# A change to a kernel

A Trainium2 kernel in raw Bass. Each change is traced through the code before it is run; then its result is given, and at the end why.

## The inputs

From the reference program:

~~~python
kernel_name = 'mk_decoder_postln_d4_seqx_r8_3918d8'
~~~

The reference program's inputs, by name, type and shape:

~~~text
x: float32 [8, 128, 256]
ctx_2048: float32 [8, 128, 256]
mask_BxS2_bk0: bool [8, 128]
L0_attn_w_qkv: float32 [3072, 256]
L0_attn_w_proj: float32 [256, 2048]
L0_xattn_Wq: float32 [512, 256]
L0_xattn_Wk: float32 [256, 64]
L0_xattn_Wv: float32 [256, 64]
L0_xattn_Wsk: float32 [256, 64]
L0_xattn_Wsv: float32 [256, 64]
L0_xattn_Wo: float32 [256, 256]
L0_ffn_weight: float32 [256, 256]
L0_ffn_lora_A: float32 [8, 16, 256]
L0_ffn_lora_B: float32 [8, 256, 16]
L0_ffn_router_w: float32 [8, 256]
L1_attn_Wq: float32 [256, 2048]
L1_attn_Wk: float32 [256, 2048]
L1_attn_Wv: float32 [256, 2048]
L1_attn_Wo: float32 [2048, 256]
L1_attn_lambda_init: float32 [16]
L1_xattn_gamma: float32 []
L1_ffn_gate_w: float32 [32, 256]
L1_ffn_Wg: float32 [32, 256, 96]
L1_ffn_Wu: float32 [32, 256, 96]
L1_ffn_Wd: float32 [32, 96, 256]
L1_ffn_cWg: float32 [16, 256, 128]
L1_ffn_cWu: float32 [16, 256, 128]
L1_ffn_cWd: float32 [16, 128, 256]
L2_attn_Wq: float32 [256, 256]
L2_attn_bq: float32 [256]
L2_attn_Wk: float32 [256, 256]
L2_attn_bk: float32 [256]
L2_attn_Wv: float32 [256, 256]
L2_attn_bv: float32 [256]
L2_attn_Wo: float32 [256, 256]
L2_attn_bo: float32 [256]
L2_xattn_w: float32 [256]
L2_xattn_u: float32 [256]
L2_ffn_Wg: float32 [16, 256]
L2_ffn_W1: float32 [16, 176, 256]
L2_ffn_W2: float32 [16, 256, 176]
L2_ffn_W3: float32 [16, 176, 256]
L2_ffn_W1s: float32 [352, 256]
L2_ffn_W2s: float32 [256, 352]
L2_ffn_W3s: float32 [352, 256]
L3_attn_in_proj_w: float32 [256, 1024]
L3_attn_conv_w: float32 [512, 1, 4]
L3_attn_conv_b: float32 [512]
L3_attn_x_proj_w: float32 [512, 160]
L3_attn_dt_proj_w: float32 [128, 512]
L3_attn_dt_proj_b: float32 [512]
L3_attn_out_proj_w: float32 [512, 256]
L3_attn_A_log: float32 [512, 16]
L3_attn_D_param: float32 [512]
L3_ffn_gate_w: float32 [8, 256]
L3_ffn_w1: float32 [8, 128, 256]
L3_ffn_w2: float32 [8, 256, 128]
L3_ffn_w3: float32 [8, 128, 256]
L3_ffn_sw1: float32 [128, 256]
L3_ffn_sw2: float32 [256, 128]
L3_ffn_sw3: float32 [128, 256]
~~~

## The kernel

This version passes the check below. Parts that the changes do not touch are left out, as marked.

~~~python
from collections import namedtuple
from contextlib import ExitStack
import numpy as np
import concourse.bass as bass
from concourse import mybir
F32 = mybir.dt.float32
F32R = mybir.dt.float32r
BF16 = mybir.dt.bfloat16
U16 = mybir.dt.uint16
U8 = mybir.dt.uint8
ALU = mybir.AluOpType
ACT = mybir.ActivationFunctionType
# ... lines 13 to 35 left out
NSEL = 24 + 32 + 25
def bits(a):
    return (np.ascontiguousarray(a, np.float32).view(np.uint32) >> 16).astype(np.uint16)
def constants():
# ... lines 40 to 59 left out
    al = np.zeros((128, 8, 512), np.float32)
# ... lines 61 to 68 left out
    sel = np.zeros((128, NSEL, 128), np.float32)
# ... lines 70 to 90 left out
class Signal:
    def __init__(self, sem, base):
        self.sem, self.base = sem, base
    def at(self, n):
        return self.sem, (self.base + n if n > 0 else 0)
class Engine:
    def __init__(self, e, sem):
        self.e, self.sem, self.n, self.seen = e, sem, 0, {}
    def wait_ge(self, sem, value):
        if value > self.seen.get(sem, 0):
            self.seen[sem] = value
            self.e.wait_ge(sem, value)
    def up(self):
        self.n += 1
        return 1
    def settle(self):
        self.wait_ge(self.sem, self.n)
    def mm(self, o, l, r, start, stop):
        return self.e.matmul(o, l, r, start=start, stop=stop, skip_group_check=True)
    def act(self, o, i, f, bias=0.0, scale=1.0):
        return self.e.activation(o, i, f, bias=bias, scale=scale)
    def tt(self, o, a, b, op):
        return self.e.tensor_tensor(o, a, b, op)
    def ts(self, o, a, s1, op0, s2=None, op1=None):
        if op1 is None:
            return self.e.tensor_scalar(o, a, s1, None, op0)
        return self.e.tensor_scalar(o, a, s1, s2, op0, op1)
    def st3(self, o, a, s, b, op0, op1):
        return self.e.scalar_tensor_tensor(out=o, in0=a, scalar=s, in1=b, op0=op0, op1=op1)
    def red(self, o, i, op, negate=None):
        return self.e.tensor_reduce(o, i, AX, op, negate=negate)
    def scan(self, o, a, b, initial, op0, op1):
        return self.e.tensor_tensor_scan(o, a, b, initial, op0, op1)
def build(nc, A, out):
    with ExitStack() as ctx:
        def sb(name, shape, dt=F32):
            return ctx.enter_context(nc.sbuf_tensor(name, shape, dt))
        def sem(name):
            return ctx.enter_context(nc.semaphore(name))
        X = sb("X", [128, 8, 256])
# ... lines 131 to 137 left out
        CR = sb("CR", [128, NSEL * 128], BF16)
# ... lines 139 to 146 left out
        with nc.sbuf_tensor("R1", [128, 12288], F32R) as R1:
            pass
        with nc.sbuf_tensor("R2", [128, 7168], F32R) as R2:
            with nc.sbuf_tensor("AR2", [128, 5120], F32) as AR2:
                pass
        banks = [ctx.enter_context(nc.psum_tensor(f"ps{i}", [128, 512], F32))[:, :] for i in range(8)]
        class Room:
            def __init__(self, *regions):
                self.left = [[t, 0, size] for t, size in regions]
            def take(self, n, dt=F32):
                w = n if dt != BF16 else (n + 1) // 2
                for r in self.left:
                    if r[1] + w <= r[2]:
                        a = r[0][:, r[1]:r[1] + w]
                        r[1] += w
                        return a.bitcast(dt) if dt == BF16 else a
                raise ValueError("no room")
            def ring(self, k, n):
                return [self.take(n) for _ in range(k)]
# ... lines 166 to 169 left out
        def stage(**counts):
            made = {}
            for name, n in counts.items():
                if name not in sems:
                    sems[name], sent[name] = sem("s_" + name), 0
                made[name] = Signal(sems[name], sent[name])
                sent[name] += n
            return namedtuple("Stage", made)(**made)
        s_own = {n: sem("s_own_" + n) for n in ("pe", "dve", "act", "pool", "sp")}
        s_x, s_c, s_n, s_y, s_al, s_sel, s_m, s_out = (sem("s_" + n) for n in ("x", "c", "n", "y", "al", "sel", "m", "out"))
        s_w = [sem(f"s_w{i}") for i in range(3)]
# ... lines 181 to 187 stand in the diff
        def cfc(n):
            return cf[:, CF[n][0]:CF[n][1]]
        def cbc(n):
            return cb[:, CB[n][0]:CB[n][1]]
        ident = cfc("id")
        identb = cbc("idb")
        alibi = CR[:, 0:8192].bitcast(F32).rearrange("p (g n) -> p g n", g=8)
        sel = CR[:, :].rearrange("p (i f) -> p i f", f=128)
        def tp(e, o, i):
            n = i.shape[0]
            return e.e.transpose(o, i, ident[0:n, 0:n])
# ... lines 199 to 202 left out
        def four(i):
            return slice(512 * i, 512 * (i + 1))
        def tok(b):
            return slice(128 * b, 128 * (b + 1))
        first_chunk = {}
        sizes = []
        for l in range(12):
            first_chunk[l] = len(sizes)
# ... lines 211 to 216 left out
        N = stage(added=96, aggr=96, rstd=96, normed=96, xturned=88, xt=88)
# ... lines 218 to 229 left out
        def dve_add(e, l, b, src, base=None, scalar=None):
            y = Y[:, b, :]
            need_x(e, l, b)
            if scalar is None:
                e.tt(y, src, X[:, b, :] if base is None else base, ALU.add).then_inc(N.added.sem, 1)
            else:
                e.st3(y, src, scalar, X[:, b, :], ALU.mult, ALU.add).then_inc(N.added.sem, 1)
# ... lines 237 to 240 left out
        def pool_rstd(e, l, b):
            e.wait_ge(*N.aggr.at(8 * l + b + 1))
            e.ts(rs[:, b:b + 1], mv[:, b, 1:2], 1e-5, ALU.add).then_inc(e.sem, e.up())
            e.settle()
            e.tt(rs[:, b:b + 1], rs[:, b:b + 1], half[:, b:b + 1], ALU.pow).then_inc(N.rstd.sem, 1)
        def dve_norm(e, l, b):
            e.wait_ge(*N.rstd.at(8 * l + b + 1))
            e.ts(X[:, b, :], Y[:, b, :], mv[:, b, 0:1], ALU.subtract, rs[:, b:b + 1], ALU.mult).then_inc(N.normed.sem, 1)
        def pe_turn_state(e, l, b):
# ... lines 250 to 252 left out
            tp(e, banks[7][:, 128:256], X[:, b, 128:256]).then_inc(N.xturned.sem, 1)
        def act_copy_state(e, l, b):
            e.wait_ge(*N.xturned.at(8 * l + b + 1))
            e.e.copy(XT[:, :, tok(b)], banks[7][:, 0:256].rearrange("p (c n) -> p c n", c=2)).then_inc(N.xt.sem, 1)
        class Halves:
            def __init__(self, l, T, hi, lo):
                self.l, self.T = l, T
                self.hi = hi.rearrange("p (c n) -> p c n", c=2)
                self.lo = lo.rearrange("p (c n) -> p c n", c=2)
            def act(self, e):
                need_room(e, self.l)
                for b in range(8):
                    need_xt(e, self.l, b)
                    e.e.copy(self.hi[:, :, tok(b)], XT[:, :, tok(b)]).then_inc(self.T.xh.sem, 1)
# ... lines 267 to 278 left out
        def pe_turn(e, E, T, n=4):
# ... lines 280 to 282 left out
        class GroupedAttention:
            def __init__(self, l):
                self.l = l
                room = Room((AR0, 11312), (AR2, 5120))
                rounded = Room((R2, 7168))
# ... lines 288 to 322 left out
            def products(g):
                heads = [("q", 0), ("q", 1)] + ([("k", 0)] if g % 2 == 0 else [])
                some = [(x, g, h, n) for n in range(2) for x, h in heads]
# ... lines 326 to 335 left out
            def parts(self, g):
# ... lines 337 to 340 left out
                some = [(wa[:, :, 256 * hf:256 * hf + 256], 0, first)]
# ... lines 342 to 347 left out
            def bank(self, job):
                return banks[self.place[job] % 2]
# ... lines 350 to 353 left out
            def pe_job(self, e, job):
# ... lines 355 to 372 left out
                else:
# ... lines 374 to 378 left out
                    wh, wl = self.half(self.WH, o, size), self.half(self.WL, o, size)
# ... lines 380 to 475 left out
            def act_split(self, e, g):
                T = self.T
                for src, o, part in self.parts(g):
                    e.wait_ge(*loaded(first_chunk[self.l] + g // 2))
                    if g:
                        e.wait_ge(*T.worked.at(self.place[self.products(g - 1)[-1]] + 1))
                    e.e.copy(self.half(self.WH, o, 2 * src.shape[2]), src).then_inc(T.wh.sem, 1)
# ... lines 483 to 550 left out
        class WindowAttention:
            def __init__(self, l):
# ... lines 553 to 555 left out
                rounded = Room((R1, 12288))
# ... lines 557 to 864 left out
        class DifferenceAttention:
            def __init__(self, l):
                self.l = l
                room = Room((AR0, 11312), (AR2, 5120))
                rounded = Room((R2, 7168))
# ... lines 870 to 903 left out
            def products(g):
                some = [(x, g, h, n) for n in range(2) for x in "qk" for h in range(2)]
# ... lines 906 to 919 left out
            def bank(self, job):
                return banks[self.place[job] % 2]
# ... lines 922 to 925 left out
            def pe_job(self, e, job):
                T, k = self.T, self.bank(job)
                self.need_bank(e, job)
                xh, xl = self.X.hi, self.X.lo
# ... lines 930 to 935 left out
                elif job[0] == "v":
# ... lines 937 to 939 left out
                    wh, wl = self.part(self.WH, 2), self.part(self.WL, 2)
# ... lines 941 to 945 left out
                else:
# ... lines 947 to 950 left out
                    wh, wl = self.part(self.WH, i), self.part(self.WL, i)
# ... lines 952 to 1064 left out
            def act_split(self, e, g):
                T = self.T
                for i, src in enumerate(self.parts(g)):
                    e.wait_ge(*loaded(first_chunk[self.l] + g // 2))
                    if g:
                        e.wait_ge(*T.worked.at(self.place[self.products(g - 1)[-1]] + 1))
                    e.e.copy(self.part(self.WH, i), src).then_inc(T.wh.sem, 1)
# ... lines 1072 to 1133 left out
        class Routing:
            def __init__(self, l, room, E, k):
                self.l, self.E, self.k = l, E, k
                def three_d(n):
                    return room.take(8 * n).rearrange("p (b e) -> p b e", b=8)
                self.lg, self.pad, self.mk, self.ex = three_d(E), three_d(E + 8), three_d(E), three_d(E)
                self.top, self.cut = three_d(8), three_d(8)
                self.m, self.s, self.s2 = room.take(8), room.take(8), room.take(8)
            def pe(self, e, wr, done):
                E = self.E
                need_room(e, self.l)
                e.wait_ge(s_c, 48)
                for b in range(8):
                    need_xt(e, self.l, b)
                    e.mm(banks[0][:, E * b:E * (b + 1)], XT[:, 0, tok(b)], wr[:, 0:E], True, False)
                    t = e.mm(banks[0][:, E * b:E * (b + 1)], XT[:, 1, tok(b)], wr[:, E:2 * E], False, True)
                t.then_inc(done.sem, 1)
# ... lines 1151 to 1189 left out
        class Lora:
            def __init__(self, l):
                self.l = l
                room = plain()
                self.R = Routing(l, room, 8, 2)
                self.a, self.at = room.ring(2, 128), room.ring(2, 128)
                w = chunk(first_chunk[l])
                self.wb = w[:, 0:512].rearrange("p (c n) -> p c n", c=2)
                self.wa = w[:, 512:768].rearrange("p (c n) -> p c n", c=2)
                self.wl, self.wr = w[:, 768:1024], w[:, 1024:1040]
                self.T = stage(logits=1, lessmax=1, lexped=1, ranked=8, weighted=8, turned=8, copied=8, wout=8)
                released[first_chunk[l]] = self.T.wout.at(8)
# ... lines 1202 to 1248 left out
            def act(self, e):
                T, l = self.T, self.l
                self.R.act_exp(e, T.lessmax, T.lexped)
                for i in range(11):
                    if 0 <= i - 2 < 8:
                        b = i - 2
                        e.wait_ge(*T.turned.at(b + 1))
                        e.wait_ge(*T.wout.at(b - 1))
                        e.e.copy(self.at[b % 2], banks[3][:, 0:128]).then_inc(T.copied.sem, 1)
                    if i >= 3:
                        act_copy_state(e, l, i - 3)
# ... lines 1260 to 1262 left out
        class ColumnAttention:
            def __init__(self, l):
                self.l = l
                room = plain()
                self.KB = room.ring(2, 2048)
                self.v4 = room.take(2 * 64 * 17).rearrange("p (c b e) -> p c b e", c=2, b=64)
                self.E, self.P = room.ring(4, 512), room.ring(3, 512)
                self.m = room.ring(4, 4)
                self.rc, self.ox = room.ring(2, 16), room.ring(2, 256)
                self.T = stage(ones=1, vplaced=2, keyed=8, scored=64, softed=64, exped=64, turned=64, copied=64, valued=64,
                               divided=8, upright=8)
            def pe(self, e):
                T, l = self.T, self.l
                need_room(e, l)
                for i in range(71):
# ... lines 1278 to 1292 left out
                    if 0 <= i - 2 < 64:
# ... lines 1294 to 1296 left out
                        pe_turn(e, self.E[j % 4], banks[3 + j % 2]).then_inc(T.turned.sem, 1)
                    if i < 64:
# ... lines 1299 to 1303 left out
                        e.mm(banks[i % 3], X[:, b, tok(qc)], self.KB[b % 2][:, four(hp)], True, True).then_inc(T.scored.sem, 1)
                    if i % 8 == 4 and i >= 12:
# ... lines 1306 to 1309 left out
                        tp(e, banks[7][:, 128:256], self.ox[b % 2][:, 128:256]).then_inc(T.upright.sem, 1)
                    if i % 8 == 6 and i >= 14:
                        pe_turn_state(e, l, i // 8 - 1)
            def dve(self, e):
                T, l = self.T, self.l
                need_room(e, l)
                for i in range(71):
                    b = i // 8 - 1
                    if i % 8 == 4 and i >= 12:
# ... lines 1319 to 1323 left out
                        e.ts(rc, rc, smc("gam"), ALU.mult).then_inc(e.sem, e.up())
                        e.settle()
                        e.wait_ge(*T.upright.at(b - 1))
                        e.tt(ox.rearrange("p (n d) -> p n d", n=16), o3[:, :, 0:16],
                             rc.unsqueeze(2).broadcast_to([128, 16, 16]), ALU.mult).then_inc(T.divided.sem, 1)
# ... lines 1329 to 1333 left out
                    if i < 64:
                        e.wait_ge(*T.scored.at(i + 1))
                        e.wait_ge(*T.turned.at(i - 3))
                        dve_soft(e, banks[i % 3], self.E[i % 4], self.m[i % 4], 2, 256, T.softed)
            def act(self, e):
                T, l = self.T, self.l
                e.wait_ge(*T.ones.at(1))
                for c in range(2):
                    e.e.copy(self.v4[:, c, :, 0:16], CT[:, c, :].rearrange("p (b d) -> p b d", d=16)).then_inc(T.vplaced.sem, 1)
                for i in range(71):
                    if 0 <= i - 2 < 64:
                        j = i - 2
                        e.wait_ge(*T.turned.at(j + 1))
                        e.wait_ge(*T.valued.at(j - 2))
                        e.e.copy(self.P[j % 3], banks[3 + j % 2]).then_inc(T.copied.sem, 1)
# ... lines 1349 to 1353 left out
            def pool(self, e):
# ... lines 1355 to 1357 left out
                for b in range(8):
                    e.wait_ge(s_y, 32)
                    e.wait_ge(*T.scored.at(8 * (b - 1)))
                    e.tt(self.KB[b % 2].rearrange("p (h n) -> p h n", h=8), CX[:, b, :].unsqueeze(1).broadcast_to([128, 8, 256]),
                         cfc("bm16").unsqueeze(2).broadcast_to([128, 8, 256]), ALU.mult).then_inc(T.keyed.sem, 1)
                    if b >= 2:
# ... lines 1364 to 1530 stand in the diff
            def pool(self, e):
# ... lines 1532 to 1557 stand in the diff
                e.settle()
                R.dve_top(e, self.clamped)
                R.dve_less_max(e, T.lessmax)
                e.wait_ge(*T.lexped.at(1))
                R.dve_mask(e)
                e.red(R.s, R.ex, ALU.add).then_inc(e.sem, e.up())
# ... lines 1564 to 1592 stand in the diff
                R.dve_logits(e, T.logits)
                R.dve_top(e, R.lg)
                R.dve_less_max(e, T.lessmax)
                e.wait_ge(*T.lexped.at(1))
                R.dve_share(e, R.s)
# ... lines 1598 to 1622 stand in the diff
                R.dve_logits(e, T.logits)
                e.ts(self.clamped, R.lg, CLAMP, ALU.min).then_inc(T.lessmax.sem, 1)
                e.wait_ge(*T.lessmax.at(1))
                R.dve_top(e, self.clamped)
                e.wait_ge(*T.lexped.at(1))
                e.ts(R.ex, R.ex, 1.0, ALU.add).then_inc(e.sem, e.up())
                e.settle()
                e.e.reciprocal(R.ex, R.ex).then_inc(e.sem, e.up())
# ... lines 1631 to 1644 stand in the diff
                self.l = l
                room = plain()
                w = chunk(first_chunk[l])
                self.ws = [w[:, 512 * i:512 * (i + 1)].rearrange("p (c n) -> p c n", c=2) for i in range(6)]
                self.q3 = room.take(2048).rearrange("p (c n) -> p c n", c=2)
                self.k3 = room.take(2048).rearrange("p (c n) -> p c n", c=2)
                self.v4 = room.take(8 * 16 * 17).rearrange("p (b h e) -> p b h e", b=8, h=16)
                self.tmp, self.KB = room.ring(4, 512), room.ring(4, 1024)
                self.E, self.P = room.ring(4, 512), room.ring(3, 512)
                self.m, self.rc = room.ring(4, 4), room.ring(2, 16)
                self.ox, self.oT = room.ring(2, 256), room.ring(2, 256)
                self.T = stage(ones=1, made=24, taken=24, roped=8, keyed=16, scored=32, softed=32, exped=32, turned=32,
                               copied=32, valued=32, divided=8, upright=8, lifted=8, biased=8, wout=8)
                released[first_chunk[l]] = self.T.wout.at(8)
            def made(self, n, x, c2, rot):
                return 12 * n + 4 * x + 2 * c2 + rot
            def pe(self, e):
                T, l = self.T, self.l
                need_room(e, l)
                e.wait_ge(*loaded(first_chunk[l]))
                for n in range(2):
                    for b in range(4 * n, 4 * n + 4):
                        need_xt(e, l, b)
                    for x in range(2):
                        for c2 in range(2):
                            for rot in range(2):
                                m = self.made(n, x, c2, rot)
                                wx = self.ws[2 * x + rot]
                                e.wait_ge(*T.taken.at(m - 1))
                                e.mm(banks[m % 2], wx[:, 0, tok(c2)], XT[:, 0, four(n)], True, False)
                                e.mm(banks[m % 2], wx[:, 1, tok(c2)], XT[:, 1, four(n)], False, True).then_inc(T.made.sem, 1)
# ... lines 1676 to 1681 left out
                for i in range(41):
# ... lines 1683 to 1694 left out
                    if 0 <= i - 3 < 32:
# ... lines 1696 to 1698 left out
                        pe_turn(e, self.E[j % 4], banks[(4, 6)[j % 2]]).then_inc(T.turned.sem, 1)
# ... lines 1700 to 1814 left out
        class WeightedKeyValues:
            def __init__(self, l):
# ... lines 1817 to 1921 left out
        class Mamba:
            def __init__(self, l):
# ... lines 1924 to 1957 left out
                self.T = stage(minusA=1, zeros=1, tapped=1, cleared=1, diagonal=1, made=8, filled=8, raised=6, summed4=2,
                               silued=8, xproj=8, squared=8, summed=8, pow=8, scaled8=8, turned8=8, split8=8, parts=2,
# ... lines 1960 to 1998 left out
            def pe_spread(self, e, q):
                T, n = self.T, q // 16
                e.wait_ge(*T.parts.at(n + 1))
                e.wait_ge(*T.Ccopied.at((q + 1) // 2))
                e.wait_ge(*T.Ctaken.at(q // 2))
                e.wait_ge(s_sel, 16)
                e.mm(banks[6], sel[0:96, 40 + q % 16, :], self.hi[n][0:96, :], True, True).then_inc(T.spreadC.sem, 1)
# ... lines 2006 to 2266 left out
                e.act(self.nA, smc("al"), ACT.Exp).then_inc(T.minusA.sem, 1)
# ... lines 2268 to 2333 left out
            def pool_parts(self, e, n):
                T, hi, mid, r = self.T, self.hi[n], self.mid, self.bcT
# ... lines 2336 to 2382 left out
        class MemoryAttention:
            def __init__(self, l):
                self.l = l
                room = plain()
                self.m8 = room.take(1024, BF16).bitcast(U8)[:, 0:1024]
                self.MF, self.MN, self.any = room.take(1024), room.take(1024), room.take(8)
                self.E, self.P = room.ring(2, 512), room.ring(2, 512)
                self.m, self.r = room.ring(2, 4), room.ring(2, 4)
                self.T = stage(scored=2, softed=2, exped=2, turned=2, copied=2, valued=8)
# ... lines 2392 to 2414 left out
            def dve(self, e):
# ... lines 2416 to 2419 left out
                e.ts(self.MN, self.MF, -1.0, ALU.add, 1e30, ALU.mult).then_inc(e.sem, e.up())
                e.red(self.any, self.MF.rearrange("p (b m) -> p b m", b=8), ALU.max).then_inc(e.sem, e.up())
                e.settle()
                for n in range(2):
# ... lines 2424 to 2426 left out
                    e.st3(E, banks[n], 0.0625, self.MF[:, four(n)], ALU.mult, ALU.mult).then_inc(e.sem, e.up())
                    e.settle()
                    e.tt(E, E, self.MN[:, four(n)], ALU.add).then_inc(e.sem, e.up())
                    e.settle()
                    e.red(m, e3, ALU.max).then_inc(e.sem, e.up())
                    e.settle()
                    e.tt(e3, e3, m.unsqueeze(2).broadcast_to([128, 4, 128]), ALU.subtract).then_inc(T.softed.sem, 1)
                    e.wait_ge(*T.exped.at(n + 1))
                    e.red(r, e3, ALU.add).then_inc(e.sem, e.up())
# ... lines 2436 to 2448 left out
            def act(self, e):
                T, l = self.T, self.l
                for n in range(2):
                    e.wait_ge(*T.softed.at(n + 1))
                    e.act(self.E[n], self.E[n], ACT.Exp).then_inc(T.exped.sem, 1)
                    e.wait_ge(*T.turned.at(n + 1))
                    e.e.copy(self.P[n], banks[4 + n]).then_inc(T.copied.sem, 1)
# ... lines 2456 to 2462 left out
        layers = [GroupedAttention(0), WindowAttention(1), Lora(2), DifferenceAttention(3), ColumnAttention(4),
# ... lines 2464 to 2466 left out
        for n in sizes:
            starts.append(starts[-1] + 128 * n)
        with nc.Block() as block:
            @block.sync
            def _(raw):
                e = Engine(raw, s_own["sp"])
                def weights(k):
# ... lines 2474 to 2479 stand in the diff
                e.e.dma_start(sm[:, :], A["small"]).then_inc(s_c, 16)
                e.e.dma_start(cf[:, :], A["cf"]).then_inc(s_c, 16)
                e.e.dma_start(X[:, :, :], A["xN"]).then_inc(s_n, 16)
                e.e.dma_start(CX[:, :, :], A["cN"]).then_inc(s_y, 16)
                e.e.dma_start(CT[:, :, :], A["cT"]).then_inc(s_y, 16)
                e.e.dma_start(alibi, A["alibi"]).then_inc(s_al, 16)
                for k in range(1, 5):
                    weights(k)
                layers[1].sp(e)
                weights(5)
# ... lines 2490 to 2500 stand in the diff
                e.wait_ge(s_out, 128)
            @block.tensor
            def _(raw):
                e = Engine(raw, s_own["pe"])
                for layer in layers:
                    layer.pe(e)
            @block.vector
            def _(raw):
                e = Engine(raw, s_own["dve"])
                for layer in layers:
                    layer.dve(e)
            @block.scalar
            def _(raw):
                e = Engine(raw, s_own["act"])
                for layer in layers:
                    layer.act(e)
            @block.gpsimd
            def _(raw):
# ... lines 2519 to 2521 left out
                for layer in layers:
# ... lines 2523 to 2526 left out
def pack(inputs):
# ... lines 2528 to 2533 left out
    if 0 in LAYERS:
        wq, wp = I["L0_attn_w_qkv"], I["L0_attn_w_proj"]
        for g in range(4):
            a = kt(wq[768 * g:768 * (g + 1)].T)
            b = wp.T[512 * g:512 * (g + 1)]
            ch.append(np.concatenate([a, kt(b)], 1))
# ... lines 2540 to 2568 left out
        def up(a, s):
            z = np.zeros((3200, 256), np.float32)
            z[0:2816] = a.reshape(2816, 256)
            z[2816:3168] = s
            return z
# ... lines 2574 to 2588 left out
    def row(a):
# ... lines 2590 to 2603 left out
    cf, cb, al, sel = constants()
# ... lines 2605 to 2627 left out
~~~

## The check

Each version is built for the chip and then run in the instruction-level simulator with its race detector on. The run must end, and the outputs must be finite and agree with the reference within bounds. A version can fail by a data race, a semaphore race, a deadlock, NaN or inf, wrong values, a read of memory that it has not written, or a refusal by the build. The simulator fills memory that was never written with NaN and refuses most reads of bytes that still belong to an earlier tile.

## Change 1, to the kernel above

~~~diff
--- before.py
+++ after.py
@@ -181,7 +181,9 @@
         s_q = [sem(f"s_q{i}") for i in range(2)]
         s_k = [sem(f"s_k{i}") for i in range(2)]
         s_b = [sem(f"s_b{i}") for i in range(2)]
+        s_sh, s_table = [sem(f"s_sh{i}") for i in range(3)], sem("s_table")
         sq = nc.dram_tensor("sq", (2, 2, 16, 3, 8, 512), F32).ap()
+        shd = nc.dram_tensor("shd", (48, 1024), F32).ap()
         sk = nc.dram_tensor("sk", (2, 2, 8, 3, 8, 512), F32).ap()
         def smc(n):
             return sm[:, SM[n][0]:SM[n][1]]
@@ -1364,167 +1366,179 @@
                         pool_rstd(e, l, b - 2)
                 for b in (6, 7):
                     pool_rstd(e, l, b)
+        shares_sent, tables_sent = [0, 0, 0], [0]
+        def side_by_side(u, width):
+            some, f = [], 0
+            while f < 128:
+                x = (128 * u + f) // width
+                n = min(128 - f, width * (x + 1) - 128 * u - f)
+                some.append((x, f, n))
+                f += n
+            return some
         class Experts:
-            def __init__(self, l, count, scaled_in, spreads):
-                self.l, self.count, self.scaled_in = l, count, scaled_in
+            LAG = 2
+            def __init__(self, l, count, entries, scaled_in):
+                self.l, self.count, self.entries, self.scaled_in = l, count, entries, scaled_in
                 self.room = room = Room((AR0, 11312))
                 rounded = Room((R1, 12288))
-                self.sg, self.tb = room.ring(3, 512), room.ring(3, 512)
-                self.bs = room.ring(2, 512) if scaled_in else None
+                self.sg, self.tb = room.ring(3, 512), room.ring(4, 512)
+                self.SH, self.shT = room.ring(3, 1024), room.take(1024)
+                self.c3 = room.take(8 * entries).rearrange("p (b e) -> p b e", b=8)
                 c2 = 2 * count
-                self.T = stage(xh=8, xs=8, wh=count, wl=count, gate=c2, value=c2, share=c2, gated=c2, upped=c2, weighted=c2,
-                               rounded=c2, rest=c2, down=c2, logits=1, lessmax=1, lexped=1, shares=spreads,
-                               turned=2 * spreads, spread=spreads, shcopied=c2 if scaled_in else 0,
-                               silued=c2 if scaled_in else 0)
+                self.T = stage(xh=8, xs=8, wh=count, wl=count, gate=c2, value=c2, gated=c2, upped=c2, weighted=c2,
+                               rounded=c2, rest=c2, down=c2, logits=1, lessmax=1, lexped=1, shares=1, shturned=2,
+                               shupright=2, silued=c2 if scaled_in else 0)
                 self.X = Halves(l, self.T, rounded.take(2048), rounded.take(2048))
-                self.WH, self.WL = rounded.ring(2, 768), rounded.ring(2, 768)
-                self.AL, self.AH = rounded.ring(2, 512), rounded.ring(2, 512)
-                self.where, u = [], 0
+                self.WH, self.WL = rounded.ring(3, 768), rounded.ring(3, 768)
+                self.AL, self.AH = rounded.ring(3, 512), rounded.ring(3, 512)
+                final = range(count - 2, count)
+                self.steps = [divmod(i, 2) for i in range(c2 - 4)] + [(u, n) for n in range(2) for u in final]
+                self.at = {un: i for i, un in enumerate(self.steps)}
+                self.where = []
                 for c, n in enumerate(CHUNKS[l]):
                     self.where += [(first_chunk[l] + c, i) for i in range(n // 768)]
                     released[first_chunk[l] + c] = self.T.wl.at(len(self.where))
+                tables_sent[0] += 16
+                self.table = tables_sent[0]
+                self.spread, self.next_share = [], 0
+                for u in range(count):
+                    shares_sent[u % 3] += 16 * len(self.rows(u))
+                    self.spread.append((s_sh[u % 3], shares_sent[u % 3]))
+            def done_with(self, u):
+                return max(self.at[u, 0], self.at[u, 1]) + 1 if u >= 0 else 0
             def weights(self, u):
                 c, o = self.where[u]
                 return chunk(c)[:, 768 * o:768 * (o + 1)]
             def bank(self, i, what):
-                return banks[4 + (3 * i + ("bgu" if self.scaled_in else "gub").index(what)) % 4]
-            def three_parts(self, E):
-                room = self.room
-                return dict(E=E, hi=room.take(1024, BF16), r=room.take(512), mid=room.take(512, BF16))
-            def pe_spread(self, e, S, cw3, s):
-                T, E = self.T, S["E"]
-                e.wait_ge(*T.shares.at(s + 1))
+                return banks[4 + 2 * (i % 2) + "gu".index(what)]
+            def sp_shares(self, e, upto):
+                T = self.T
+                while self.next_share < min(upto, self.count):
+                    u = self.next_share
+                    if u == 0:
+                        e.wait_ge(*T.shupright.at(2))
+                        e.e.dma_start(shd[0:self.entries], self.shT[0:self.entries, :]).then_inc(s_table, 16)
+                        e.wait_ge(s_table, self.table)
+                    e.wait_ge(*T.weighted.at(self.done_with(u - 3)))
+                    for x, f, n in self.rows(u):
+                        e.e.dma_start(self.SH[u % 3][f:f + n, :], shd[x].partition_broadcast(n)).then_inc(self.spread[u][0], 16)
+                    self.next_share += 1
+            def pe_turn_shares(self, e):
+                T = self.T
+                e.wait_ge(*T.shares.at(1))
                 for n in range(2):
-                    if s:
-                        e.wait_ge(*T.spread.at(s))
                     for b in range(4):
-                        t = tp(e, banks[n][0:E, tok(b)], cw3[:, 4 * n + b, :])
-                    t.then_inc(T.turned.sem, 1)
-            def dve_spread(self, e, S, s):
-                T, E, hi, r, mid = self.T, S["E"], S["hi"], S["r"], S["mid"]
-                e.e.memset(hi[0:96, :], 0.0).then_inc(e.sem, e.up())
+                        t = tp(e, banks[n][0:self.entries, tok(b)], self.c3[:, 4 * n + b, :])
+                    t.then_inc(T.shturned.sem, 1)
+            def act_turn_shares(self, e):
+                T = self.T
                 for n in range(2):
-                    k, sl = banks[n], four(n)
-                    e.wait_ge(*T.turned.at(2 * s + n + 1))
-                    e.settle()
-                    e.e.tensor_copy(hi[0:E, sl], k[0:E, :]).then_inc(e.sem, e.up())
-                    e.settle()
-                    e.tt(r[0:E, :], k[0:E, :], hi[0:E, sl], ALU.subtract).then_inc(e.sem, e.up())
-                    e.settle()
-                    e.e.tensor_copy(mid[0:E, :], r[0:E, :]).then_inc(e.sem, e.up())
-                    e.settle()
-                    e.tt(r[0:E, :], r[0:E, :], mid[0:E, :], ALU.subtract).then_inc(e.sem, e.up())
-                    e.settle()
-                    e.e.tensor_copy(hi[32:32 + E, sl], mid[0:E, :]).then_inc(e.sem, e.up())
-                    t = e.e.tensor_copy(hi[64:64 + E, sl], r[0:E, :])
-                    t.then_inc(e.sem, e.up()) if n == 0 else t.then_inc(T.spread.sem, 1)
-            def pe_step(self, e, i, hi, row):
-                T = self.T
-                u, n = divmod(i, 2)
-                wh, wl = self.WH[u % 2], self.WL[u % 2]
+                    e.wait_ge(*T.shturned.at(n + 1))
+                    e.e.copy(self.shT[0:self.entries, four(n)], banks[n][0:self.entries, :]).then_inc(T.shupright.sem, 1)
+            def pe_step(self, e, i):
+                T = self.T
+                u, n = self.steps[i]
+                wh, wl = self.WH[u % 3], self.WL[u % 3]
                 xh, xl, sl = self.X.hi, self.X.lo, four(n)
-                def share():
-                    e.wait_ge(*(T.upped.at(i - 1) if self.scaled_in else T.upped.at(i)))
-                    e.wait_ge(s_sel, 16)
-                    e.wait_ge(*T.spread.at(2 if row >= 24 and self.count == 40 else 1))
-                    e.mm(self.bank(i, "b"), sel[0:96, row, :], hi[0:96, sl], True, True).then_inc(T.share.sem, 1)
-                def product(what, o, done):
+                e.wait_ge(*T.wl.at(u + 1))
+                e.wait_ge(*T.xs.at(4 * n + 4))
+                for what, o, free, done in (("g", 0, T.gated, T.gate), ("u", 256, T.upped, T.value)):
                     k = self.bank(i, what)
-                    e.wait_ge(*T.wl.at(u + 1))
-                    e.wait_ge(*T.xs.at(4 * n + 4))
+                    e.wait_ge(*free.at(i - 1))
                     three(e, k, wh[:, o:o + 128], wl[:, o:o + 128], xh[:, 0, sl], xl[:, 0, sl], True, False)
                     three(e, k, wh[:, o + 128:o + 256], wl[:, o + 128:o + 256], xh[:, 1, sl], xl[:, 1, sl], False,
                           True).then_inc(done.sem, 1)
-                if self.scaled_in:
-                    share()
-                    e.wait_ge(*T.shcopied.at(i))
-                    product("g", 0, T.gate)
-                    e.wait_ge(*T.gated.at(i))
-                    product("u", 256, T.value)
-                else:
-                    e.wait_ge(*T.weighted.at(i - 1))
-                    product("g", 0, T.gate)
-                    e.wait_ge(*T.gated.at(i))
-                    product("u", 256, T.value)
-                    share()
             def pe_down(self, e, i):
                 T = self.T
-                u, n = divmod(i, 2)
-                wh, wl = self.WH[u % 2][:, 512:768], self.WL[u % 2][:, 512:768]
-                ah, al = self.AH[i % 2], self.AL[i % 2]
+                u, n = self.steps[i]
+                wh, wl = self.WH[u % 3][:, 512:768], self.WL[u % 3][:, 512:768]
+                ah, al = self.AH[i % 3], self.AL[i % 3]
                 e.wait_ge(*T.rest.at(i + 1))
                 for j in range(4):
                     k = banks[2 * n + j // 2]
                     t = three(e, k[:, 256 * (j % 2):256 * (j % 2 + 1)], ah[:, tok(j)], al[:, tok(j)], wh, wl,
                               u == 0 and j % 2 == 0, u == self.count - 1 and j % 2 == 1)
                 t.then_inc(T.down.sem, 1)
-            def pe_run(self, e, rows):
-                for i in range(2 * self.count + 1):
-                    if i < 2 * self.count:
-                        self.pe_step(e, i, *rows(i // 2))
-                    if i:
-                        self.pe_down(e, i - 1)
+            def pe(self, e):
+                T, c2 = self.T, 2 * self.count
+                self.R.pe(e, self.router, T.logits)
+                for i in range(c2 + self.LAG):
+                    if i < c2:
+                        self.pe_step(e, i)
+                    if i == 1:
+                        self.pe_turn_shares(e)
+                    if i == self.LAG:
+                        e.wait_ge(*T.shupright.at(2))
+                    if i >= self.LAG:
+                        self.pe_down(e, i - self.LAG)
                 if self.l < 11:
                     for b in range(8):
                         pe_turn_state(e, self.l, b)
             def dve_run(self, e):
-                T = self.T
-                for i in range(2 * self.count):
-                    s, a = self.sg[i % 3], self.tb[i % 3]
-                    if self.scaled_in:
-                        q = self.bs[i % 2]
-                        e.wait_ge(*T.shcopied.at(i + 1))
-                        e.wait_ge(*T.gate.at(i + 1))
-                        e.wait_ge(*T.weighted.at(i - 2))
-                        e.tt(s, self.bank(i, "g"), q, ALU.mult).then_inc(T.gated.sem, 1)
-                        e.wait_ge(*T.value.at(i + 1))
-                        e.wait_ge(*T.rest.at(i - 2))
-                        e.tt(a, self.bank(i, "u"), q, ALU.mult).then_inc(T.upped.sem, 1)
+                T, c2 = self.T, 2 * self.count
+                for j in range(c2 + 1):
+                    if j < c2:
+                        u, n = self.steps[j]
+                        s, a, q = self.sg[j % 3], self.tb[j % 4], self.SH[u % 3][:, four(n)]
+                        if self.scaled_in:
+                            e.wait_ge(*self.spread[u])
+                            e.wait_ge(*T.gate.at(j + 1))
+                            e.wait_ge(*T.weighted.at(j - 2))
+                            e.tt(s, self.bank(j, "g"), q, ALU.mult).then_inc(T.gated.sem, 1)
+                        else:
+                            e.wait_ge(*T.gated.at(j + 1))
+                            q = s
+                        e.wait_ge(*T.value.at(j + 1))
+                        e.wait_ge(*T.rest.at(j - 3))
+                        e.wait_ge(*T.rounded.at(j - 3))
+                        e.tt(a, self.bank(j, "u"), q, ALU.mult).then_inc(T.upped.sem, 1)
+                    i = j - 1
+                    if i >= 0:
+                        u, n = self.steps[i]
+                        a = self.tb[i % 4]
                         e.wait_ge(*T.upped.at(i + 1))
-                        e.wait_ge(*T.silued.at(i + 1))
-                        e.tt(a, a, s, ALU.mult).then_inc(T.weighted.sem, 1)
-                    else:
-                        e.wait_ge(*T.gated.at(i + 1))
-                        e.wait_ge(*T.value.at(i + 1))
-                        e.wait_ge(*T.rest.at(i - 2))
-                        e.tt(a, self.bank(i, "u"), s, ALU.mult).then_inc(T.upped.sem, 1)
-                        e.wait_ge(*T.upped.at(i + 1))
-                        e.wait_ge(*T.share.at(i + 1))
-                        e.tt(a, a, self.bank(i, "b"), ALU.mult).then_inc(T.weighted.sem, 1)
-                    e.wait_ge(*T.rounded.at(i + 1))
-                    e.wait_ge(*T.down.at(i - 1))
-                    e.tt(self.AL[i % 2], a, self.AH[i % 2], ALU.subtract).then_inc(T.rest.sem, 1)
-                l, c = self.l, self.count
+                        if self.scaled_in:
+                            e.wait_ge(*T.silued.at(i + 1))
+                            e.tt(a, a, self.sg[i % 3], ALU.mult).then_inc(T.weighted.sem, 1)
+                        else:
+                            e.wait_ge(*self.spread[u])
+                            e.tt(a, a, self.SH[u % 3][:, four(n)], ALU.mult).then_inc(T.weighted.sem, 1)
+                        e.wait_ge(*T.rounded.at(i + 1))
+                        e.wait_ge(*T.down.at(i - 2))
+                        e.tt(self.AL[i % 3], a, self.AH[i % 3], ALU.subtract).then_inc(T.rest.sem, 1)
+                l = self.l
                 for b in range(9):
                     if b < 8:
-                        e.wait_ge(*T.down.at(2 * c - 1 if b < 4 else 2 * c))
+                        e.wait_ge(*T.down.at(c2 - 2 if b < 4 else c2))
                         dve_add(e, l, b, banks[b // 2][:, 256 * (b % 2):256 * (b % 2 + 1)])
                     if b:
                         dve_norm(e, l, b - 1)
             def act_split(self, e, u):
                 T = self.T
                 e.wait_ge(*loaded(self.where[u][0]))
-                e.wait_ge(*T.down.at(2 * u - 2))
-                e.e.copy(self.WH[u % 2], self.weights(u)).then_inc(T.wh.sem, 1)
+                e.wait_ge(*T.down.at(self.done_with(u - 3)))
+                e.e.copy(self.WH[u % 3], self.weights(u)).then_inc(T.wh.sem, 1)
             def act_run(self, e):
-                T = self.T
-                for i in range(2 * self.count):
-                    s, a = self.sg[i % 3], self.tb[i % 3]
-                    if i % 2 and i // 2 + 1 < self.count:
-                        self.act_split(e, i // 2 + 1)
-                    if self.scaled_in:
-                        e.wait_ge(*T.share.at(i + 1))
-                        e.wait_ge(*T.upped.at(i - 1))
-                        e.e.copy(self.bs[i % 2], self.bank(i, "b")).then_inc(T.shcopied.sem, 1)
-                        e.wait_ge(*T.gated.at(i + 1))
-                        e.act(s, s, ACT.Silu).then_inc(T.silued.sem, 1)
-                    else:
-                        e.wait_ge(*T.gate.at(i + 1))
-                        e.wait_ge(*T.upped.at(i - 2))
-                        e.act(s, self.bank(i, "g"), ACT.Silu).then_inc(T.gated.sem, 1)
-                    e.wait_ge(*T.weighted.at(i + 1))
-                    e.wait_ge(*T.down.at(i - 1))
-                    e.e.copy(self.AH[i % 2], a).then_inc(T.rounded.sem, 1)
+                T, c2 = self.T, 2 * self.count
+                for j in range(c2 + 1):
+                    if j < c2:
+                        s = self.sg[j % 3]
+                        if self.scaled_in:
+                            e.wait_ge(*T.gated.at(j + 1))
+                            e.act(s, s, ACT.Silu).then_inc(T.silued.sem, 1)
+                        else:
+                            e.wait_ge(*T.gate.at(j + 1))
+                            e.wait_ge(*T.upped.at(j - 2))
+                            e.act(s, self.bank(j, "g"), ACT.Silu).then_inc(T.gated.sem, 1)
+                    if j == 1 and not self.scaled_in:
+                        self.act_turn_shares(e)
+                    i = j - 1
+                    if i >= 0:
+                        e.wait_ge(*T.weighted.at(i + 1))
+                        e.wait_ge(*T.down.at(i - 2))
+                        e.e.copy(self.AH[i % 3], self.tb[i % 4]).then_inc(T.rounded.sem, 1)
+                    if j % 2 == 0 and 3 <= j // 2 + 1 < self.count:
+                        self.act_split(e, j // 2 + 1)
                 if self.l < 11:
                     for b in range(8):
                         act_copy_state(e, self.l, b)
@@ -1532,26 +1546,21 @@
                 T = self.T
                 for u in range(self.count):
                     e.wait_ge(*T.wh.at(u + 1))
-                    e.wait_ge(*T.down.at(2 * u - 2))
-                    e.tt(self.WL[u % 2], self.weights(u), self.WH[u % 2], ALU.subtract).then_inc(T.wl.sem, 1)
+                    e.wait_ge(*T.down.at(self.done_with(u - 3)))
+                    e.tt(self.WL[u % 3], self.weights(u), self.WH[u % 3], ALU.subtract).then_inc(T.wl.sem, 1)
                 for b in range(8):
                     pool_rstd(e, self.l, b)
         class LargeAndSmallExperts(Experts):
             def __init__(self, l):
-                super().__init__(l, 40, False, 2)
-                room = self.room
-                self.R = Routing(l, room, 32, 4)
-                self.clamped = room.take(256).rearrange("p (b e) -> p b e", b=8)
-                self.pair = room.take(128).rearrange("p (b e) -> p b e", b=8)
-                self.S1, self.S2 = self.three_parts(32), self.three_parts(16)
-            def pe(self, e):
-                R = self.R
-                R.pe(e, smc("r1"), self.T.logits)
-                self.pe_spread(e, self.S1, R.ex, 0)
-                self.pe_spread(e, self.S2, self.pair, 1)
-                self.pe_run(e, lambda u: (self.S1["hi"] if u < 24 else self.S2["hi"], u))
+                super().__init__(l, 40, 48, False)
+                self.R = Routing(l, self.room, 32, 4)
+                self.clamped = self.room.take(256).rearrange("p (b e) -> p b e", b=8)
+                self.router = smc("r1")
+            @staticmethod
+            def rows(u):
+                return side_by_side(u, 96) if u < 24 else [(8 + u, 0, 128)]
             def dve(self, e):
-                T, R = self.T, self.R
+                T, R, large, pair = self.T, self.R, self.c3[:, :, 0:32], self.c3[:, :, 32:48]
                 self.X.dve(e)
                 R.dve_logits(e, T.logits)
                 e.ts(self.clamped, R.lg, CLAMP, ALU.min).then_inc(e.sem, e.up())
@@ -1564,29 +1573,26 @@
                 e.settle()
                 e.e.reciprocal(R.s, R.s).then_inc(e.sem, e.up())
                 e.settle()
-                e.tt(R.ex, R.ex, R.s.unsqueeze(2).broadcast_to([128, 8, 32]), ALU.mult).then_inc(T.shares.sem, 1)
-                e.wait_ge(*T.shares.at(1))
-                e.red(self.pair, R.ex.rearrange("p b (e two) -> p b e two", two=2), ALU.add).then_inc(e.sem, e.up())
-                e.settle()
-                e.ts(self.pair, self.pair, 0.05, ALU.mult).then_inc(T.shares.sem, 1)
-                self.dve_spread(e, self.S1, 0)
-                self.dve_spread(e, self.S2, 1)
+                e.tt(large, R.ex, R.s.unsqueeze(2).broadcast_to([128, 8, 32]), ALU.mult).then_inc(e.sem, e.up())
+                e.settle()
+                e.red(pair, large.rearrange("p b (e two) -> p b e two", two=2), ALU.add).then_inc(e.sem, e.up())
+                e.settle()
+                e.ts(pair, pair, 0.05, ALU.mult).then_inc(T.shares.sem, 1)
                 self.dve_run(e)
             def act(self, e):
                 self.X.act(e)
-                self.act_split(e, 0)
+                for u in range(3):
+                    self.act_split(e, u)
                 self.R.act_exp(e, self.T.lessmax, self.T.lexped)
                 self.act_run(e)
         class SharedAndFourExperts(Experts):
             def __init__(self, l):
-                super().__init__(l, 25, False, 1)
+                super().__init__(l, 25, 17, False)
                 self.R = Routing(l, self.room, 16, 4)
-                self.c3 = self.room.take(8 * 17).rearrange("p (b e) -> p b e", b=8)
-                self.S = self.three_parts(17)
-            def pe(self, e):
-                self.R.pe(e, smc("r2"), self.T.logits)
-                self.pe_spread(e, self.S, self.c3, 0)
-                self.pe_run(e, lambda u: (self.S["hi"], 56 + u))
+                self.router = smc("r2")
+            @staticmethod
+            def rows(u):
+                return side_by_side(u, 176) if u < 22 else [(16, 0, 128)]
             def dve(self, e):
                 T, R = self.T, self.R
                 self.X.dve(e)
@@ -1598,25 +1604,22 @@
                 e.e.memset(self.c3[:, :, 16:17], 1.0).then_inc(e.sem, e.up())
                 e.settle()
                 e.tt(self.c3[:, :, 0:16], R.ex, R.mk, ALU.mult).then_inc(T.shares.sem, 1)
-                self.dve_spread(e, self.S, 0)
                 self.dve_run(e)
             def act(self, e):
                 self.X.act(e)
-                self.act_split(e, 0)
+                for u in range(3):
+                    self.act_split(e, u)
                 self.R.act_exp(e, self.T.lessmax, self.T.lexped)
                 self.act_run(e)
         class SharedAndTwoExperts(Experts):
             def __init__(self, l):
-                super().__init__(l, 9, True, 1)
-                room = self.room
-                self.R = Routing(l, room, 8, 2)
-                self.clamped = room.take(64).rearrange("p (b e) -> p b e", b=8)
-                self.c3 = room.take(8 * 9).rearrange("p (b e) -> p b e", b=8)
-                self.S = self.three_parts(9)
-            def pe(self, e):
-                self.R.pe(e, smc("r3"), self.T.logits)
-                self.pe_spread(e, self.S, self.c3, 0)
-                self.pe_run(e, lambda u: (self.S["hi"], 24 + u))
+                super().__init__(l, 9, 9, True)
+                self.R = Routing(l, self.room, 8, 2)
+                self.clamped = self.room.take(64).rearrange("p (b e) -> p b e", b=8)
+                self.router = smc("r3")
+            @staticmethod
+            def rows(u):
+                return [(u, 0, 128)]
             def dve(self, e):
                 T, R = self.T, self.R
                 self.X.dve(e)
@@ -1631,14 +1634,15 @@
                 e.e.memset(self.c3[:, :, 8:9], 1.0).then_inc(e.sem, e.up())
                 e.settle()
                 e.tt(self.c3[:, :, 0:8], R.ex, R.mk, ALU.mult).then_inc(T.shares.sem, 1)
-                self.dve_spread(e, self.S, 0)
                 self.dve_run(e)
             def act(self, e):
                 T = self.T
                 self.X.act(e)
-                self.act_split(e, 0)
+                for u in range(3):
+                    self.act_split(e, u)
                 e.wait_ge(*T.lessmax.at(1))
                 e.act(self.R.ex, self.R.lg, ACT.Exp, scale=-1.0).then_inc(T.lexped.sem, 1)
+                self.act_turn_shares(e)
                 self.act_run(e)
         class RotaryAttention:
             def __init__(self, l):
@@ -2474,6 +2478,11 @@
                     if k >= 3:
                         e.wait_ge(*released[k - 3])
                     e.e.dma_start(chunk(k), A["wts"][starts[k]:starts[k + 1]].rearrange("(p n) -> p n", p=128)).then_inc(s_w[k % 3], 16)
+                def released_by_shares(k):
+                    for l in (5, 8):
+                        c = k - first_chunk[l]
+                        if c >= 0:
+                            layers[l].sp_shares(e, 5 * (c + 1) + 3)
                 e.e.dma_start(XT[:, :, :], A["xT"]).then_inc(s_x, 16)
                 weights(0)
                 e.e.dma_start(cb[:, :].bitcast(U16), A["cb"]).then_inc(s_c, 16)
@@ -2490,11 +2499,14 @@
                 e.wait_ge(*layers[1].T.biased.at(64))
                 e.e.dma_start(CR[:, :].bitcast(U16), A["sel"]).then_inc(s_sel, 16)
                 for k in range(6, first_chunk[10]):
+                    released_by_shares(k - 3)
                     weights(k)
+                layers[8].sp_shares(e, 25)
                 need_room(e, 10)
                 e.e.dma_start(layers[10].m8, A["mask"].partition_broadcast(128)).then_inc(s_m, 16)
                 for k in range(first_chunk[10], len(sizes)):
                     weights(k)
+                layers[11].sp_shares(e, 9)
                 for b in range(8):
                     e.wait_ge(*N.normed.at(88 + b + 1))
                     e.e.dma_start(out[b], X[:, b, :]).then_inc(s_out, 16)
~~~

### Trace

1. The hunks in order.
   - Hunk 1: new semaphores `s_sh[0..2]` and `s_table`, and DRAM `shd` (48,1024).
   - Hunk 2, `Experts`:
     - rings of 3 for `sg`, `SH`, `WH`, `WL`, `AH`, `AL`, and of 4 for `tb`; new `shT` and `c3`.
     - a new step order, with the last two units regrouped by half, and a new assignment of banks 4..7.
     - shares go PE transpose (banks 0, 1) → ACT copy → `shd` → broadcast DMA into `SH`, replacing selector matmuls.
     - the down product lags by 2; the DVE and ACT loops are skewed by one.
   - Hunks 3 to 7: Pool waits use `done_with`; the three subclasses get `rows`, `router`, and three early splits.
   - Hunks 8 and 9: SP issues the shares between weight loads.

2. Space, largest case (40 units, 48 entries), in fp32 words. AR0: 1536 + 2048 + 3072 + 1024 + 384 = 8064; routing with E=32 adds 256+320+256+256+64+64+24 = 1240, and `clamped` 256, giving 9560 of 11312. R1: 4096 for the halves, 4608 for `WH` and `WL`, 3072 for `AH` and `AL`, giving 11776 of 12288. Both fit, and the outer allocations do not change.

3. Do the row maps cover 128 partitions correctly? Width 96, u=0: (0,0,96),(1,96,32). u=1: (1,0,64),(2,64,64). u=2: (2,0,32),(3,32,96). u=23 ends at row 3072 = 32·96. Small units use 8+u = 32..47, which are the `pair` columns. Width 176 over 22 units gives 2816 = 16·176, then row 16. Layer 11 uses rows 0..8. No row falls outside `entries`.

4. Who writes `c3`? Layer 5 writes `large`, settles, reduces into `pair`, settles, and scales with `T.shares`. Layers 8 and 11 memset the shared column, settle, then write the rest with `T.shares`. PE waits `T.shares.at(1)`, so every column exists. The transposes fill 512 columns of banks 0 and 1; ACT waits `shturned.at(n + 1)` and fills both halves of `shT`; SP waits `shupright.at(2)` before storing it. `wait_ge(s_table, self.table)` stands between the store and the broadcasts, which the Trainium skill's DMA page requires, since DMAs on one queue are not ordered.

5. Banks 0 and 1 also hold logits and later the down sums. DVE reads the logits before it signals `shares`. PE waits `shupright.at(2)` at i == 2 before the first `pe_down`. The first down in each bank starts with `u == 0 and j % 2 == 0`, while j=1 relies on cleared bits as the PSUM page describes: the start clears the whole bank's bits, and unset columns are overwritten. Regrouping the final units does not disturb this; only u=0 starts.

6. Banks 4..7: step i writes 4+2(i%2) and the next one. Before step 2, `gated.at(1)` and `upped.at(1)` cover step 0's readers. At step 79, `at(78)` covers step 77. Bank 7 is free for `pe_turn_state`, whose omitted wait precedes the printed transposes; the final adds depend on down 80, hence on the last `upped`.

7. SBUF rings. `tb[4%4]` at j=4 waits `rest.at(1)` and `rounded.at(1)`, so both readers of step 0 are done. `sg` at j=3 waits `upped.at(1)`, or `weighted.at(1)` in the scaled form. `AH[3%3]` and `AL[3%3]` wait `down.at(1)`. `WH[3%3]` and `WL` wait `down.at(done_with(0))` = 2. Unit 39 waits `done_with(36)` = 74, which is steps 72 and 73. All are exact, not one short.

8. Final order for 40 units: steps 76..79 are (38,0),(39,0),(38,1),(39,1). Does `down.at(c2 - 2)` = 78 finish the first half? Downs 0..77 include (39,0), so banks 0 and 1 are complete while PE writes 2 and 3. `act_split` for unit 39 comes at j=76, before step 77 needs `wl.at(40)`.

9. `SH` and its semaphore. Share u waits `weighted.at(done_with(u - 3))`. DVE waited `spread[u-3]` before those products, so all DMAs of u-3 have landed before u's increments begin; no wait can be met by a mixture. Across layers, `done_with` gives 0 for u<3, but SP first waits this layer's `shupright`, which follows the earlier layer's DVE work and its waits on every share. The same chain orders rewriting `shd`.

10. Start-up deadlock? Unscaled: PE runs steps 0 and 1 with no freeing wait, then needs `shares`; DVE computes them after ACT's exponential, which precedes `act_run`. ACT does gates 0 and 1, then `act_turn_shares` at j=1, before its first `weighted` wait. DVE does `upped` 0 and 1, and only then waits `spread[0]`. Scaled: DVE waits `spread[0]` at j=0, and ACT turns the shares before `act_run`. No cycle.

11. Skewed loops in the middle, j=10. DVE needs `gated.at(11)`, from ACT at j=10; ACT's j=9 rounding needs weighted step 8, done by DVE at j=9 after `gated.at(10)`, which ACT gives earlier in j=9. PE step 10 follows down 7, whose `rest` DVE did at j=8. `act_split(6)` at j=10 waits `down.at(8)`, step 7. The order closes.

12. SP ordering. `CHUNKS` is left out; `5 * (c + 1) + 3` implies five units a chunk, matching 40 and 25. For c=0, SP issues shares 0..7 before `weights(f+3)`. Share 7 waits weighted step 9, which DVE reaches at j=10, needing unit 5 in chunk f+1. ACT's split 5 at j=8 needs the same chunk. That load was issued already, as was f+2. Then `released[f]` needs `wl` of unit 4, which needs downs of unit 1 only. For c=7, `min` caps at 40. Layer 8 is completed by `sp_shares(e, 25)` and layer 11 by `sp_shares(e, 9)` after all loads; its share 8 waits `weighted.at(12)`, reached at j=12 with unit 6's share issued.

13. Operands: DMA takes any start partition, SBUF only; ACT and DVE touch PSUM from partition 0; Pool touches none. Names removed, such as `three_parts`, `pe_spread` of `Experts` and `T.spread`, have no remaining printed use in these classes; Mamba defines its own `pe_spread`.

14. Nothing fails on the printed lines. The riskiest new access is the broadcast DMA into `SH[u % 3]`, closed by `e.wait_ge(*T.weighted.at(self.done_with(u - 3)))`; the residual risk is a chunk size other than five in the omitted table. The forecast is that the version ends with correct values.

Verdict before the run: it passes the check (chance of passing: 84 in 100).

### Result

The version passed the check. It also gave the right result on a Trainium2 chip.

## Why change 1 passed

A near version deadlocked:

~~~text
DeadlockException: Deadlock detected!
simulate(): machine quiescent with 32 timeline(s) still parked — deadlock:
  core 0 I-15241: parked on SemWait { wait: SyncWait { sync_type: semaphore, id: 177, ant_name: Some("s_gated"), wait_mode: sem_ge_imm, wait_value: Some(3), wait_reg: None }, receive_overhead_ns: 11 }
  core 0 I-160: parked on SemWait { wait: SyncWait { sync_type: semaphore, id: 170, ant_name: Some("s_weighted"), wait_mode: sem_ge_imm, wait_value: Some(10), wait_reg: None }, receive_overhead_ns: 0 }
[cut]
~~~

From that version to this one (the hunks that bear on the fault; 3 others are left out):

~~~diff
--- before.py
+++ after.py
@@ -1377,5 +1377,5 @@
             return some
         class Experts:
-            LAG = 3
+            LAG = 2
             def __init__(self, l, count, entries, scaled_in):
                 self.l, self.count, self.entries, self.scaled_in = l, count, entries, scaled_in
@@ -1493,5 +1493,5 @@
                         e.wait_ge(*T.rounded.at(j - 3))
                         e.tt(a, self.bank(j, "u"), q, ALU.mult).then_inc(T.upped.sem, 1)
-                    i = j - 2
+                    i = j - 1
                     if i >= 0:
                         u, n = self.steps[i]
@@ -1521,7 +1521,5 @@
             def act_run(self, e):
                 T, c2 = self.T, 2 * self.count
-                for j in range(c2 + 2):
-                    if j % 2 == 0 and j and j // 2 + 2 < self.count:
-                        self.act_split(e, j // 2 + 2)
+                for j in range(c2 + 1):
                     if j < c2:
                         s = self.sg[j % 3]
@@ -1535,9 +1533,11 @@
                     if j == 1 and not self.scaled_in:
                         self.act_turn_shares(e)
-                    i = j - 2
+                    i = j - 1
                     if i >= 0:
                         e.wait_ge(*T.weighted.at(i + 1))
                         e.wait_ge(*T.down.at(i - 2))
                         e.e.copy(self.AH[i % 3], self.tb[i % 4]).then_inc(T.rounded.sem, 1)
+                    if j % 2 == 0 and 3 <= j // 2 + 1 < self.count:
+                        self.act_split(e, j // 2 + 1)
                 if self.l < 11:
                     for b in range(8):
~~~

The place most easily broken is ACT's splitting of unit 3, which reuses `WH[0]`. `act_split` waits `T.down.at(self.done_with(u - 3))`; for unit 3 that is 2.

The near version called `act_split(3)` at j=2, ahead of that trip's gate activation. Down 2 needs `T.rest.at(2)`, which DVE produced at j=3 because `i = j - 2`. But DVE at j=2 first waits `T.gated.at(3)`, which ACT signals only after that split. With `LAG = 3`, PE also meets `gated.at(3)` in step 4, before `pe_down(1)`.

The message fits. A wait on `s_gated` for 3 is likely DVE's at j=2 (the message names no engine), taking base 0; PE stops sooner, in `pe_down(0)` on `rest.at(1)`, which DVE would give later in that trip. `s_weighted` for 10 is likely SP's share 3, since `Lora` has already counted `weighted=8` on that semaphore and `done_with(0)` is 2, and is a consequence.

Here the split stands last in the trip, at j=4 for unit 3: `if j % 2 == 0 and 3 <= j // 2 + 1 < self.count`. By then gates 0 to 4 are issued. DVE yields `rest` 2 at j=2, and PE runs `pe_down(1)` at i=3 after `gated.at(2)`. The deciding rule is from the code: each engine's waits block its later instructions. Restoring single lines is not run.

The trace in hindsight. Step 11 decided it, by running the skewed loops and placing `act_split(6)` against `down.at(8)`. Step 10 ran only the first trips and did not reach unit 3's split, the near version's failing point.

Step 1: "Hunks 8 and 9" is false; the diff has eight hunks, SP's are 7 and 8, and "Hunks 3 to 7" should be 3 to 6. Step 5: "Banks 0 and 1 also hold logits" is false for the printed `Routing.pe`, which writes `banks[0]` alone. Step 6: "the final adds depend on down 80" is false for b below 4, which wait `down.at(c2 - 2)`; bank 7 is safe because PE's last `pe_down` waits `rest.at(80)`, which follows the last `upped`. Step 12: "needs downs of unit 1 only" is false; `down.at(4)` counts the four downs of units 0 and 1.

Step 12's five units a chunk rests on omitted `CHUNKS`; the pass settles that the share and load order ends.

To carry over. When loops on several engines are skewed and a buffer refill sits inside one, run the first refill by hand: check that the release it waits for needs nothing the same engine issues after it.
